# A change to a kernel

A Trainium2 kernel in raw Bass. Each change is traced through the code before it is run; then its result is given, and at the end why.

## The inputs

The reference program's inputs, by name, type and shape:

~~~text
x: float32 [16, 128, 256]
ctx_2048: float32 [16, 128, 256]
mask_BxS2_ff1: float32 [16, 128]
L0_attn_Wq: float32 [256, 256]
L0_attn_bq: float32 [256]
L0_attn_Bq: float32 [16, 256]
L0_attn_Aq: float32 [256, 16]
L0_attn_Wk: float32 [256, 256]
L0_attn_bk: float32 [256]
L0_attn_Bk: float32 [16, 256]
L0_attn_Ak: float32 [256, 16]
L0_attn_Wv: float32 [256, 256]
L0_attn_bv: float32 [256]
L0_attn_Bv: float32 [16, 256]
L0_attn_Av: float32 [256, 16]
L0_attn_Wo: float32 [256, 256]
L0_attn_bo: float32 [256]
L0_attn_Bo: float32 [16, 256]
L0_attn_Ao: float32 [256, 16]
L0_xattn_ssm_kernel: float32 [16, 256]
L0_xattn_D: float32 [16]
L0_ffn_W: float32 [256, 256]
L0_ffn_gate_w: float32 [8, 256]
L0_ffn_A: float32 [8, 16, 256]
L0_ffn_B: float32 [8, 256, 16]
L1_attn_W_K: float32 [16, 128, 256]
L1_attn_W_Q: float32 [16, 128, 256]
L1_attn_W_V: float32 [16, 128, 256]
L1_attn_W_O: float32 [256, 2048]
L1_xattn_Wq: float32 [256, 256]
L1_xattn_bq: float32 [256]
L1_xattn_Wk: float32 [256, 256]
L1_xattn_bk: float32 [256]
L1_xattn_Wv: float32 [256, 256]
L1_xattn_bv: float32 [256]
L1_xattn_Wqf: float32 [64, 16]
L1_xattn_Wkf: float32 [64, 16]
L1_xattn_Wo: float32 [256, 256]
L1_xattn_bo: float32 [256]
L1_ffn_sim_matrix: float32 [256, 32]
L1_ffn_gates: float32 [32]
L1_ffn_w_q: float32 [32, 64, 256]
L1_ffn_w_k: float32 [32, 64, 256]
L1_ffn_w_v: float32 [32, 64, 256]
L1_ffn_o_weights: float32 [32, 64, 256]
~~~

## The kernel

This version passes the check below. Parts that the changes do not touch are left out, as marked.

~~~python
from collections import namedtuple
from contextlib import ExitStack
import concourse.bass as bass
from concourse import mybir
F32 = mybir.dt.float32
F32R = mybir.dt.float32r
ALU = mybir.AluOpType
ACT = mybir.ActivationFunctionType
AX = mybir.AxisListType.X
P = 128
NB = 16
G = 4
NG = NB // G
D = 256
DC = D // P
# ... lines 16 to 19 left out
Event = namedtuple("Event", "sem base")
def reached(eng, event, count):
    eng.wait_ge(event.sem, event.base + count)
class Chain:
    def __init__(self, eng, sem, it, per, base=0):
        self.eng, self.sem, self.it, self.per, self.n, self.base = eng, sem, it, per, 0, base
    def done(self, ins):
        self.n += 1
        ins.then_inc(self.sem, 1)
        self.eng.wait_ge(self.sem, self.base + self.it * self.per + self.n)
    def close(self):
        assert self.n == self.per, (self.n, self.per)
def product(nc, out, a, b, start, stop):
    nc.tensor.matmul(out, a[0], b[0], start=start, stop=False, skip_group_check=True)
    nc.tensor.matmul(out, a[0], b[1], start=False, stop=False, skip_group_check=True)
    return nc.tensor.matmul(out, a[1], b[0], start=False, stop=stop, skip_group_check=True)
# ... lines 36 to 42 left out
    def event(self, name):
        return self.finished.pop(0) if self.finished else Event(self.sem(name), 0)
# ... lines 45 to 51 left out
class Norm:
# ... lines 53 to 61 left out
        sem = lambda n: nc.alloc_semaphore(name=f"norm_{n}")
        self.s_chain = sem("chain")
# ... lines 64 to 69 left out
    def enter_stage(self, stage, split_stages, banks):
        self.base, self.split_base, self.banks = stage * NG, split_stages * NG, banks
    def done(self, it):
        return it + (self.base + 1)
# ... lines 74 to 78 left out
    def vector_stats(self, dve, it, g=None):
# ... lines 80 to 82 left out
        chain = Chain(dve, self.s_chain, self.base + it, 2)
# ... lines 84 to 91 left out
        nc.vector.tensor_scalar(self.rstd[:], self.meanvar[:, :, 1], EPS, None, ALU.add).then_inc(self.s_var, 1)
# ... lines 93 to 97 left out
    def vector_variance(self, dve, it):
        nc = self.nc
        dve.wait_ge(self.s_chain, 2 * (self.base + it) + 1)
# ... lines 101 to 104 left out
        dve.wait_ge(self.s_chain, 2 * (self.base + it) + 2)
        nc.vector.tensor_scalar(self.rstd[:], self.meanvar[:, :, 1], EPS, None, ALU.add).then_inc(self.s_var, 1)
    def vector_apply_half(self, dve, it, g, half):
        if half == 0:
            dve.wait_ge(self.s_pool, self.done(it))
        for j in (2 * half, 2 * half + 1):
            last = self.nc.vector.tensor_scalar(self.xn[:, j, :], self.pr.x[:, g * G + j, :], self.meanvar[:, j, 0:1],
                                                self.rstd[:, j:j + 1], ALU.subtract, ALU.mult)
        if half == 1:
            last.then_inc(self.s_xn, 1)
    def vector_apply(self, dve, it, g=None):
# ... lines 116 to 119 left out
        for j in range(G):
            last = nc.vector.tensor_scalar(self.xn[:, j, :], x[:, g * G + j, :], self.meanvar[:, j, 0:1],
                                           self.rstd[:, j:j + 1], ALU.subtract, ALU.mult)
# ... lines 123 to 149 left out
def lora_attention(pr, ctx):
    nc, io, x, banks = pr.nc, pr.io, pr.x, pr.banks
    H, HD, R = 16, 16, 16
    RG = 4
# ... lines 154 to 158 left out
    sem = lambda n: pr.sem(f"la_{n}")
# ... lines 160 to 174 left out
    NP, NS = 3, 4
# ... lines 176 to 243 left out
    def gpsimd_program(pool):
# ... lines 245 to 248 left out
        def add_bias(t, j):
            pool.wait_ge(norm.s_xn, norm.done(t))
            own = x[:, t * G + j, :]
            nc.gpsimd.tensor_tensor(own, own, out_bias[:], ALU.add).then_inc(xb_ok, 1)
        def normalise(n):
            pool.wait_ge(r_ok, n + 1)
            own = prob[:, n % NP]
            nc.gpsimd.tensor_tensor(own, own, rsum[:, n % NS, :].unsqueeze(2).to_broadcast([P, 4, P]), ALU.mult)\
# ... lines 257 to 278 left out
    def tensor_program(pe, ahead):
        norm.enter_stage(0, 0, b_p)
        def q_or_k(t, m, n, bank, done, parts=range(DC)):
# ... lines 282 to 286 left out
        def values(t, half, bank, parts=range(2)):
# ... lines 288 to 321 left out
        def weigh(n):
# ... lines 323 to 328 left out
            for s in range(4):
                last = nc.tensor.matmul(b_v[VW * s:VW * s + VW, r // 2 * P:r // 2 * P + P],
                                        v[:, t % 2, j, head(r, s), :], probT[:, n % 2, s, :],
                                        start=(r == 0), stop=(r == RG - 1), skip_group_check=True)
# ... lines 333 to 399 left out
        def keep_busy(count):
            for _ in range(count):
                nc.tensor.matmul(b_t[:, 0:D], lora_b[:, 0:P], lora_a[:, :], start=True, stop=True)
# ... lines 403 to 408 left out
        keep_busy(8)
# ... lines 410 to 412 left out
        keep_busy(3)
# ... lines 414 to 421 left out
        for c in range(DC):
            last = nc.tensor.matmul(b_t[:, 0:D], v_bias[:, c:c + 1].to_broadcast([P, P]), w_raw[:, 3, c, :],
# ... lines 424 to 457 left out
    def scalar_program(act):
# ... lines 459 to 482 left out
        def exps(n):
            act.wait_ge(max_ok, n + 1)
            wait(act, t_ps, n - NP + 1)
            for s in range(4):
                last = nc.scalar.activation(prob[:, n % NP, s, :], b_s[n % RG][:, s * P:(s + 1) * P], ACT.Exp,
                                            bias=negmax[:, n % NS, s:s + 1],
                                            accum_out=sums[:, n % NS, s:s + 1])
# ... lines 490 to 554 left out
    def vector_program(dve, ahead):
        norm.enter_stage(0, 0, b_p)
        def row_max(n):
            dve.wait_ge(s_ps, n + 1)
            nc.vector.tensor_reduce(negmax[:, n % NS, :], b_s[n % RG][:, :].rearrange("p (s k) -> p s k", s=4),
                                    AX, ALU.max, negate=True).then_inc(max_ok, 1)
# ... lines 561 to 572 left out
        def update(b):
            dve.wait_ge(xb_ok, b + 1)
            dve.wait_ge(o_ps, b + 1)
            nc.vector.tensor_tensor(x[:, b, :], b_p[1][:, 0:D], x[:, b, :], ALU.add).then_inc(x_ok, 1)
# ... lines 577 to 606 left out
        def fold(n):
            dve.wait_ge(w_ps, 1)
            nc.vector.scalar_tensor_tensor(w_raw[:, n], b_s[n][:, :].rearrange("p (c o) -> p c o", c=DC),
                                           LORA, w_raw[:, n], ALU.mult, ALU.add).then_inc(w_f32, 1)
# ... lines 611 to 627 left out
        for e in range(2):
            ins = nc.vector.tensor_scalar(q_bias[:, e, :], qk_bias[:, 0, :], parity[:, e:e + 1], None, ALU.mult)
# ... lines 630 to 641 left out
        nc.vector.tensor_tensor(out_bias[:], b_t[:, 0:D], out_bias[:], ALU.add).then_inc(bias_ok, 1)
# ... lines 643 to 677 left out
def conv_piece(pr, i, d, half):
    own = conv_input(pr, i)[:, half]
    return pr.nc.gpsimd.tensor_tensor(pr.kk[i % 2][:, half, :, OFF[d]:OFF[d] + CONV_C - d], own[:, :, 0:CONV_C - d],
                                      own[:, :, d:CONV_C], ALU.mult)
def conv_head(pr, i, h, bank):
# ... lines 683 to 686 left out
    pr.nc.tensor.matmul(lo, same, early, start=True, stop=True, skip_group_check=True)
    pr.nc.tensor.matmul(hi, same, late, start=True, stop=False, skip_group_check=True)
    return pr.nc.tensor.matmul(hi, across, early, start=False, stop=True, skip_group_check=True)
# ... lines 690 to 692 left out
def add_skip(pr, h):
    pr.nc.vector.scalar_tensor_tensor(pr.toep[:, h, 0:P], pr.anti[:], pr.skip[:, h:h + 1], pr.toep[:, h, 0:P],
                                      ALU.mult, ALU.add).then_inc(pr.skip_ok, 1)
# ... lines 696 to 698 left out
def linear_attention(pr, sb, mix):
    nc, io, x, banks = pr.nc, pr.io, pr.x, pr.banks
    H, HD, F = 16, 16, 64
    RG = 4
# ... lines 703 to 705 left out
    event = lambda n: pr.event(f"li_{n}")
    norm = pr.norm
    K, V, Q, O = range(4)
# ... lines 709 to 713 left out
    mask = sb("li_mask", [P, NB])
# ... lines 715 to 744 left out
    chain_s = event("vector_chain")
# ... lines 746 to 766 left out
    def sync_program(sp):
        sp.wait_ge(pr.wide_u_ps, 2 * (NG - 1))
        for t, src in ((bqk[:], io["li_bqk"]), (wf[:], io["li_wf"]), (mask[:], io["li_mask"]),
# ... lines 770 to 788 left out
    def gpsimd_program(pool):
        norm.enter_stage(4, 2, [b_p] * 2)
        def add_bias(t):
            pool.wait_ge(norm.s_xn, norm.done(t))
            for j in range(G):
                own = x[:, t * G + j, :]
                ins = nc.gpsimd.tensor_tensor(own, own, out_bias[:], ALU.add)
# ... lines 796 to 1008 left out
    def scalar_program(act):
        norm.enter_stage(4, 2, [b_p] * 2)
        def keep_query_features(t, m):
            reached(act, qf_ps, DC * t + m + 1)
            for r in range(RG):
                ins = nc.scalar.activation(qp[:, t % 2, RG * m + r, :], b_f[:, r, :], ACT.Relu)
            ins.then_inc(qf_ok.sem, 1)
        def keep_first_query_features():
            reached(act, qf_ps, 2)
            for r in range(2, RG):
                ins = nc.scalar.activation(qp[:, 0, RG + r, :], FIRST_BANKS[r], ACT.Relu)
# ... lines 1020 to 1084 left out
    def vector_program(dve):
# ... lines 1086 to 1091 left out
        def keep_values(n):
            reached(dve, v_ps, n + 1)
            wait(dve, kv_ps, n - 1)
            nc.vector.tensor_tensor(va[:, n % 2, :, 0:HD], b_v[:, 0:D].rearrange("p (h d) -> p h d", h=H),
                                    v_bias[:].rearrange("p (h d) -> p h d", h=H), ALU.add).then_inc(v_ok.sem, 1)
        def keep_key_features(n):
            reached(dve, kf_ps, n + 1)
            wait(dve, kv_ps, n - 1)
            nc.vector.tensor_scalar(kp[:, n % 2].rearrange("p (m r) f -> p r m f", m=DC),
                                    b_f[:, :, 0:D].rearrange("p r (m f) -> p r m f", m=DC), 0.0, mask[:, n:n + 1],
                                    ALU.max, ALU.mult).then_inc(kf_ok.sem, 1)
        def divide(n, chain):
            reached(dve, den_ok, n + 1)
            chain.done(nc.vector.reciprocal(rden[:], den[:]))
            nc.vector.tensor_tensor(o[:, n % 2].rearrange("p c t -> p (c t)"), b_nd[:, 0:D], rden[:], ALU.mult)\
                .then_inc(o_ok.sem, 1)
        def update(n):
            reached(dve, xb_ok, n // G + 1)
            reached(dve, o_ps, n + 1)
            nc.vector.tensor_tensor(x[:, n, :], out_bank(n), x[:, n, :], ALU.add).then_inc(x_ok.sem, 1)
        chain = Chain(dve, chain_s.sem, 0, NB, chain_s.base)
        keep_first_query_features()
        reached(dve, loaded, 16 * NLOAD)
        reached(dve, clear, 3)
        keep_key_features(0)
        keep_values(0)
        norm.lo_chunk(dve, 1, 0, b_p, *norm.xT)
        keep_values(1)
        for n in range(NB):
            g, j = divmod(n, G)
            t = g + 1
            if n + 1 < NB:
                keep_key_features(n + 1)
            if VALUES_AHEAD[n]:
                keep_values(n + 2)
            if t + 1 < NG and j == 3:
                norm.lo_chunk(dve, t + 1, 0, b_p, *norm.xT)
            if 0 < n < NB - 1:
                update(n - 1)
            if n == NB - 2:
                reached(dve, x_ok, n)
                mix.vector_tail_stats(0)
                mix.vector_tail_stats(1)
                mix.vector_tail_var(dve, 0, 2, 1)
            if n == NB - 1:
                dve.wait_ge(norm.s_tr, DC * norm.done(NG + 2))
                mix.vector_tail_apply(dve, 0, 2, 1)
            if n in MIX_STATS:
                part, half = MIX_STATS[n]
                reached(dve, x_ok, G * part + 2 * half + 2)
                norm.vector_stats_half(dve, NG + part, part, half)
                if half == 1:
                    norm.vector_variance(dve, NG + part)
            divide(n, chain)
            if n + 2 < NB and not VALUES_AHEAD[n]:
                keep_values(n + 2)
            if t < NG and j == 0:
                norm.lo_chunk(dve, t, 1, b_p, *norm.xT)
            if t + 1 < NG and j == 1:
                norm.vector_stats(dve, t + 1)
            if t + 1 < NG and j == 2:
                norm.vector_apply(dve, t + 1)
            if n == SETUP_AT:
                mix.vector_setup(dve)
            if n == LENGTH_AT:
                mix.vector_length(dve)
            if n in MIX_APPLY:
                part = MIX_APPLY[n]
                if part > 0:
                    dve.wait_ge(norm.s_tr, DC * norm.done(NG + part - 1))
                norm.vector_apply(dve, NG + part)
        update(NB - 2)
        reached(dve, x_ok, NB - 1)
        mix.vector_tail_stats(2)
        mix.vector_tail_var(dve, 2, 3, 2)
        update(NB - 1)
        reached(dve, x_ok, NB)
        mix.vector_tail_stats(3)
        mix.vector_tail_var(dve, 3, 4, 3)
        mix.vector_tail_apply(dve, 2, 3, 2)
        mix.vector_tail_sums(dve, 0, 2, 1)
        mix.vector_tail_apply(dve, 3, 4, 3)
        chain.close()
    Programs = namedtuple("Programs", "sync gpsimd_early gpsimd tensor_early tensor_keys tensor scalar_early scalar "
                                      "vector_early vector")
    return Programs(sync_program, gpsimd_early, gpsimd_program, tensor_early, tensor_keys, tensor_program,
                    scalar_early, scalar_program, vector_early, vector_program)
class ExpertMix:
    E, H, K = 32, 64, 16
    RG = P // E
    LOW = -3e38
    PARTS = ((0, 4), (4, 8), (8, 12), (12, 14), (14, 16))
    H_BANKS, OUT_BANKS = (0, 1, 2, 3, 2), (4, 6, 0, 4, 6)
    H_BY = ((0, 1), (1, 1), (0, 2), (0, 3), (0, 4))
    def __init__(self, pr):
        nc = pr.nc
        self.nc, self.pr = nc, pr
        event = lambda n: pr.event(f"em_{n}")
        self.loaded, self.w_loaded, self.const_ok = event("loaded"), event("w_loaded"), event("consts")
        self.kept = event("input_kept")
        self.s_stats, self.s_aggr, self.s_var = event("tail_stats"), event("tail_aggr"), event("tail_var_ready")
        self.s_rstd, self.s_xn, self.s_tr = event("tail_rstd_ready"), event("tail_xn_ready"), event("tail_xT_in_psum")
        self.rep_tail, self.rep_ok = event("rep_of_the_tail"), event("rep_ready")
# ... lines 1195 to 1200 stand in the diff
        self.v_ok = [event("mix_v_kept_act"), event("mix_v_kept_vec")]
        self.o_ok = [event("mix_o_kept_act"), event("mix_o_kept_vec")]
        self.h_ps, self.h_ok = event("hT_in_psum"), [event("hT_kept_act"), event("hT_kept_vec")]
        self.out_ps, self.x_ok, self.stored = event("out_in_psum"), event("x_updated"), event("stored")
        self.chain_s, self.setup_s = event("vector_chain"), event("setup_chain")
    def allocate(self, ctx):
        nc, E, RG = self.nc, self.E, self.RG
        sb = lambda n, shape, dt=F32: ctx.enter_context(nc.sbuf_tensor(f"em_{n}", shape, dt))
        self.w = sb("w", [P, 2, 4096])
        self.xT = sb("xT", [P, DC, NB, P])
        self.rep = sb("rep", [P, DC, NB])
        self.rep2 = sb("rep2", [P, DC, NB])
        self.stats = sb("stats", [P, G, 6])
        self.meanvar = sb("meanvar", [P, G, 2])
        self.rstd = sb("rstd", [P, G])
        self.xn = self.pr.norm.xn
        self.simT = sb("simT", [E, D])
        self.simT2 = sb("simT2", [E, D])
        self.sim_len = sb("sim_len", [E, 1])
        self.sim = sb("sim", [P, DC, E])
        self.gates = sb("gates", [NB, E])
        self.sig = sb("sig", [NB, E])
        self.row_group = sb("row_group", [P, 2 * RG])
        self.ones = sb("ones", [P, NB])
        self.repn = sb("repn", [NB, 1])
        self.logit = sb("logit", [NB, E])
        self.gated = sb("gated", [NB, E])
        self.weight = sb("weight", [NB, E])
        self.act_mask = sb("act_mask", [NB, E])
        self.best = sb("best", [NB, 2, 8])
        self.left = sb("left", [NB, 2, E])
        self.small = sb("small", [NB, 4])
        self.route = sb("route", [NB, RG, E])
        self.routeT = sb("routeT", [P, 2, RG, NB])
    def share(self, kt32, qp):
        self.wvT = kt32[:].rearrange("p c b t -> p (c b t)").rearrange("p (c b r h) -> p c b r h", c=DC, b=NB, r=2)
        flat = qp[:].rearrange("p t n -> p (t n)")
        half = NB * P
        self.wo = flat[:, 0:half].rearrange("p (b d) -> p b d", b=NB)
        self.hT = flat[:, half:2 * half].rearrange("p (b t) -> p b t", b=NB)
    def sync_loads(self, sp):
        io = self.pr.io
        sp.dma_start(self.simT[:], io["em_simT"]).then_inc(self.loaded.sem, 16)
        sp.dma_start(self.gates[:], io["em_gates"]).then_inc(self.loaded.sem, 16)
        sp.dma_start(self.row_group[:], io["em_row_group"]).then_inc(self.loaded.sem, 16)
    def sync_stores(self, sp):
        x, out = self.pr.x, self.pr.io["out"]
        for g in range(NG):
            for b in range(G * g, G * g + G, 2):
                reached(sp, self.x_ok, 2 * g + 2 if g < NG - 1 else b // 2 + 1)
                sp.dma_start(out[b:b + 2].rearrange("b t d -> t b d"), x[:, b:b + 2, :]).then_inc(self.stored.sem, 16)
        reached(sp, self.stored, 16 * NB // 2)
    def gpsimd_setup(self, pool):
        self.nc.gpsimd.memset(self.ones[:], 1.0).then_inc(self.const_ok.sem, 1)
        reached(pool, self.rn_in, 1)
        self.nc.gpsimd.tensor_tensor(self.sim_len[:], self.sim_len[:], self.pr.minus_half[0:self.E, 0:1], ALU.pow)\
            .then_inc(self.rn_ok.sem, 1)
    def gpsimd_finish(self, pool):
        half = self.pr.minus_half
        for n, (first, last) in enumerate(((0, 2), (2, 3), (3, 4))):
            own = self.rstd[:, first:last]
            reached(pool, self.s_var, n + 1)
            self.nc.gpsimd.tensor_tensor(own, own, half[:, first:last], ALU.pow).then_inc(self.s_rstd.sem, 1)
        reached(pool, self.rn_in, 2)
        self.nc.gpsimd.tensor_tensor(self.repn[:], self.repn[:], half[0:NB, 0:1], ALU.pow).then_inc(self.rn_ok.sem, 1)
    def vector_setup(self, dve):
        nc = self.nc
        reached(dve, self.loaded, 16 * 3)
        chain = Chain(dve, self.setup_s.sem, 0, 2, self.setup_s.base)
        chain.done(nc.vector.tensor_tensor(self.simT2[:], self.simT[:], self.simT[:], ALU.mult))
        nc.vector.tensor_reduce(self.sim_len[:], self.simT2[:], AX, ALU.add).then_inc(self.rn_in.sem, 1)
        reached(dve, self.sig_in, 1)
        chain.done(nc.vector.tensor_scalar(self.sig[:], self.sig[:], 1.0, None, ALU.add))
        chain.close()
        nc.vector.reciprocal(self.sig[:], self.sig[:]).then_inc(self.setup_s.sem, 1)
    def vector_length(self, dve):
        nc = self.nc
        reached(dve, self.rn_ok, 1)
        nc.vector.tensor_scalar(self.simT[:], self.simT[:], self.sim_len[:, 0:1], None, ALU.mult)\
            .then_inc(self.simn_ok.sem, 1)
    def vector_tail_stats(self, j):
        self.nc.vector.bn_stats(self.stats[:, j, :], self.pr.x[:, NB - G + j, :]).then_inc(self.s_stats.sem, 1)
    def vector_tail_var(self, dve, first, last, n):
        reached(dve, self.s_stats, last)
        for j in range(first, last):
            ins = self.nc.vector.bn_aggr(self.meanvar[:, j, :], self.stats[:, j, :])
        ins.then_inc(self.s_aggr.sem, 1)
        reached(dve, self.s_aggr, n)
        self.nc.vector.tensor_scalar(self.rstd[:, first:last], self.meanvar[:, first:last, 1], EPS, None, ALU.add)\
            .then_inc(self.s_var.sem, 1)
    def vector_tail_apply(self, dve, first, last, n):
        reached(dve, self.s_rstd, n)
        for j in range(first, last):
            ins = self.nc.vector.tensor_scalar(self.xn[:, j, :], self.pr.x[:, NB - G + j, :],
                                               self.meanvar[:, j, 0:1], self.rstd[:, j:j + 1],
                                               ALU.subtract, ALU.mult)
        ins.then_inc(self.s_xn.sem, 1)
    def tail_bank(self, first, last):
        bank = self.pr.banks[{0: 2, 2: 3, 3: 5}[first]]
        return bank[:, 0:DC * (last - first) * P].rearrange("p (c b t) -> p c b t", c=DC, b=last - first)
    def tensor_tail_turn(self, pe, first, last, n):
        bank = self.tail_bank(first, last)
        reached(pe, self.s_xn, n)
        for c in range(DC):
            for j in range(first, last):
                ins = self.nc.tensor.transpose(bank[:, c, j - first, :], self.xn[:, j, c * P:(c + 1) * P],
                                               self.pr.ident[:])
        ins.then_inc(self.s_tr.sem, 1)
    def vector_tail_sums(self, dve, first, last, n):
        reached(dve, self.s_tr, n)
        at = NB - G + first
        self.nc.vector.tensor_reduce(self.rep[:, :, at:at + last - first], self.tail_bank(first, last), AX, ALU.add)\
            .then_inc(self.rep_tail.sem, 1)
    def v_banks(self, n):
        c, half = divmod(n, 2)
        own = self.pr.banks[n].rearrange("p (h g b) -> p h g b", h=8, g=self.RG)
        for r in range(2):
            out = self.wvT[:, c, :, r].rearrange("p b (g h) -> p h g b", g=self.RG)[:, 8 * half:8 * half + 8]
            yield out, own
    def o_bank(self, n):
        out = self.wo.rearrange("p b (q i) -> p i q b", q=self.RG)[:, 8 * n:8 * n + 8]
        return out, self.pr.banks[4 + n].rearrange("p (i q b) -> p i q b", i=8, q=self.RG)
    def h_bank(self, n):
        first, last = self.PARTS[n]
        own = self.pr.banks[self.H_BANKS[n]][:, 0:(last - first) * P]
        return self.hT[:, first:last, :], own.rearrange("p (b t) -> p b t", b=last - first)
    def mix(self, bank, m, w):
        route = self.routeT[:].rearrange("p r g b -> p (r g b)")
        width = 2 if m < 7 else 1
        return self.nc.tensor.matmul(bank[:, m * 64:(m + width) * 64], w, route[:, 0:width * 64], start=True,
                                     stop=True, skip_group_check=True)
    def tensor_sim(self, pe, bank):
        E = self.E
        reached(pe, self.simn_ok, 1)
        for c in range(DC):
            last = self.nc.tensor.transpose(bank[:, c * E:(c + 1) * E], self.simT[:, c * P:(c + 1) * P],
                                            self.pr.ident[0:E, 0:E])
        last.then_inc(self.simT_ps.sem, 1)
    def tensor_program(self, pe):
        nc, pr, banks = self.nc, self.pr, self.pr.banks
        E, H = self.E, self.H
        ident, xT, rep = pr.ident, self.xT, self.rep
        def keep_busy(count, width=512):
            for _ in range(count):
                nc.tensor.matmul(banks[1][:, 0:width], self.w[:, 0, 0:P], self.w[:, 0, 0:width], start=True, stop=True)
        keep_busy(2)
        self.tensor_tail_turn(pe, 2, 3, 2)
        self.tensor_tail_turn(pe, 3, 4, 3)
        keep_busy(1)
# ... lines 1350 to 1363 stand in the diff
            .then_inc(self.rT_ps.sem, 1)
        reached(pe, self.kept, 3 * DC + 3)
        reached(pe, self.rT_ok, 1)
        for n in range(4):
            c, half = divmod(n, 2)
            for m in range(8):
                at = (8 * half + m) * D + c * P
                last = self.mix(banks[n], m, self.w[:, 0, at:at + P])
            last.then_inc(self.v_ps.sem, 1)
        for n in range(4):
            for m in range(8):
                at = (8 * n + m) * P
                last = self.mix(banks[4 + n], m, self.w[:, 1, at:at + P])
            last.then_inc(self.o_ps.sem, 1)
        def inputs(n):
            first, last_b = self.PARTS[n]
            for b in range(first, last_b):
                at = (b - first) * P
                for c in range(DC):
                    last = nc.tensor.matmul(banks[self.H_BANKS[n]][:, at:at + P],
                                            self.wvT[:, c, b].rearrange("p r h -> p (r h)"), xT[:, c, b, :],
                                            start=(c == 0), stop=(c == DC - 1))
            last.then_inc(self.h_ps.sem, 1)
        def outputs(n):
            first, last_b = self.PARTS[n]
            reached(pe, self.h_ok[self.H_BY[n][0]], self.H_BY[n][1])
            for b in range(first, last_b):
                at = (b - first) * P
                for half in range(2):
                    rows = slice(H * half, H * half + H)
                    last = nc.tensor.matmul(banks[self.OUT_BANKS[n] + half][:, at:at + P], self.hT[rows, b, :],
                                            self.wo[rows, b, :], start=True, stop=True)
            last.then_inc(self.out_ps.sem, 1)
        for part in self.v_ok:
            reached(pe, part, 2)
        inputs(0)
        inputs(1)
        for part in self.o_ok:
            reached(pe, part, 2)
        outputs(0)
        inputs(2)
        outputs(1)
        inputs(3)
        outputs(2)
        reached(pe, self.h_ok[0], 2)
        inputs(4)
        reached(pe, self.x_ok, 2)
        outputs(3)
        reached(pe, self.x_ok, 4)
        outputs(4)
    def scalar_setup(self, act):
        reached(act, self.loaded, 16 * 3)
        self.nc.scalar.activation(self.sig[:], self.gates[:], ACT.Exp, scale=-1.0).then_inc(self.sig_in.sem, 1)
    def scalar_keep(self, act, it, g, c):
        norm = self.pr.norm
        act.wait_ge(norm.s_tr, DC * (norm.done(it) - 1) + c + 1)
        for j in range(G):
            last = self.nc.scalar.activation(self.xT[:, c, g * G + j, :], norm.banks[c][:, j * P:(j + 1) * P],
                                             ACT.Identity, accum_out=self.rep[:, c, g * G + j:g * G + j + 1])
        last.then_inc(self.kept.sem, 1)
    def scalar_sim(self, act, bank):
        reached(act, self.simT_ps, 1)
        self.nc.scalar.copy(self.sim[:], bank[:, 0:DC * self.E].rearrange("p (c e) -> p c e", c=DC))\
            .then_inc(self.sim_ok.sem, 1)
    def scalar_program(self, act):
        nc, banks = self.nc, self.pr.banks
        for n, (first, last) in enumerate(((0, 2), (2, 3), (3, 4))):
            reached(act, self.rep_tail, n + 1)
# ... lines 1432 to 1437 stand in the diff
            for out, own in self.v_banks(n):
                last = nc.scalar.copy(out, own)
            last.then_inc(self.v_ok[0].sem, 1)
        for n in (0, 2):
            reached(act, self.o_ps, n + 1)
            nc.scalar.copy(*self.o_bank(n)).then_inc(self.o_ok[0].sem, 1)
        for n in (0, 2, 3, 4):
            reached(act, self.h_ps, n + 1)
            nc.scalar.copy(*self.h_bank(n)).then_inc(self.h_ok[0].sem, 1)
    def vector_program(self, dve):
        nc, x, banks = self.nc, self.pr.x, self.pr.banks
# ... lines 1449 to 1484 stand in the diff
        nc.vector.tensor_tensor(
            self.routeT[:].rearrange("p r g b -> p (r g) b"),
            banks[7][:, 0:NB].unsqueeze(1).to_broadcast([P, 2 * RG, NB]),
            self.row_group[:].unsqueeze(2).to_broadcast([P, 2 * RG, NB]), ALU.mult)\
            .then_inc(self.rT_ok.sem, 1)
        for n in (1, 3):
            reached(dve, self.v_ps, n + 1)
            for out, own in self.v_banks(n):
                last = nc.vector.tensor_copy(out, own)
            last.then_inc(self.v_ok[1].sem, 1)
        for n in (1, 3):
            reached(dve, self.o_ps, n + 1)
            nc.vector.tensor_copy(*self.o_bank(n)).then_inc(self.o_ok[1].sem, 1)
        def keep_inputs(n):
            reached(dve, self.h_ps, n + 1)
            nc.vector.tensor_copy(*self.h_bank(n)).then_inc(self.h_ok[1].sem, 1)
        def add_outputs(n):
            first, last = self.PARTS[n]
            count, at = last - first, self.OUT_BANKS[n]
            reached(dve, self.out_ps, n + 1)
            if count == G:
                for half in range(2):
                    own = x[:, first:last, P * half:P * half + P]
                    nc.vector.tensor_tensor(own, banks[at + half].rearrange("p (b d) -> p b d", b=G), own, ALU.add)\
                        .then_inc(self.x_ok.sem, 1)
            else:
                own = x[:, first:last, :].rearrange("p b (h d) -> p h b d", h=2)
                nc.vector.tensor_tensor(own, self.pr.psum[:, at:at + 2, 0:count * P]
                                        .rearrange("p h (b d) -> p h b d", b=count), own, ALU.add)\
                    .then_inc(self.x_ok.sem, 1)
        keep_inputs(1)
        for n in range(5):
            add_outputs(n)
def stage_both_layers(pr, layer, lora):
    nc, io, x, banks = pr.nc, pr.io, pr.x, pr.banks
    H, HD = 16, 128
    VH = WIDE_HEADS
    SCALE = HD ** -0.5
    E, R, TOP, ALPHA = 8, 16, 2, 16.0
    W = D + E * R + E
    b_p, b_s, b_t, b_z, b_o = banks[0:2], banks[2:4], banks[4], banks[5], banks[6:8]
    CH, C = CONV_H, CONV_C
    b_n, b_c, b_x = banks[0:2], banks[2:4], banks[4:8]
    b_first = [banks[n] for n in (2, 3, 0, 1)]
    with ExitStack() as ctx:
        sb = lambda n, shape, dt=F32: layer.enter_context(nc.sbuf_tensor(f"wa_{n}", shape, dt))
        sem = lambda n: pr.sem(f"wa_{n}")
        norm = pr.norm
        xT = norm.xT
        cT, yq = pr.cT, pr.yq
        xe = pr.xe
        le_w, le_u = pr.le_w32, pr.le_u32
        v = sb("v", [P, 2, G, VH * HD])
        z = (sb("z_hi", [P, 2, GT], F32R), sb("z_lo", [P, 2, GT], F32R))
        causal = sb("causal", [P, P])
        q = sb("q", [P, 2, GT])
        k = sb("k", [P, 2, GT])
        negmax = sb("negmax", [P, 2, G])
        sums = sb("sums", [P, 2, G])
        rsum = sb("rsum", [P, 2, G])
        prob = sb("prob", [P, 2, G, P])
        probT = sb("probT", [P, 2, G, P])
        h_logit = pr.h_or_w[:, 0:G * (E * R + E)].rearrange("p (b n) -> p b n", b=G)
        h, logit = h_logit[:, :, 0:E * R], h_logit[:, :, E * R:E * R + E]
        hT = xe[:, 0, :]
        nbias = sb("nbias", [P, G])
        stat = sb("stat", [P, 4, G])
        gate = sb("gate", [P, G, E])
        left = sb("left", [P, G, E])
        top = sb("top", [P, G, E])
        rank = sb("rank", [P, G, E])
        LOW, NO_LOGIT = -3.0e38, 3.0e38
        lora_sync, lora_gpsimd, lora_tensor, lora_scalar, lora_vector = lora
        kk_ok, sq_ok = sem("kk_ready"), sem("kk_squares")
        c_ps, c_ok = sem("conv_in_psum"), sem("conv_ready")
        yq_ok, slot_ps, cx_ok = sem("yq_ready"), sem("slot_turned"), sem("x_of_conv_updated")
        new_ps, nbias_ok = sem("first_experts_in_psum"), sem("nbias_ready")
        loaded = sem("masks_loaded")
        w_in = [sem(f"weights_loaded{n}") for n in range(H // VH)]
        w_hi, w_ok = sem("weights_hi"), sem("weights_ready")
# ... lines 1565 to 1572 left out
        chain_s, gate_s = sem("vector_chain"), sem("gating_chain")
# ... lines 1574 to 1639 left out
        def _(pool):
# ... lines 1641 to 1647 left out
            def normalise(n, s):
                pool.wait_ge(r_ok, BASE + n + 1)
                nc.gpsimd.tensor_tensor(prob[:, s], prob[:, s], rsum[:, s, :].unsqueeze(2).to_broadcast([P, G, P]),
                                        ALU.mult).then_inc(prob_ok, 1)
# ... lines 1652 to 1682 left out
        def _(pe):
# ... lines 1684 to 1691 left out
            def sum_slot(i, s):
# ... lines 1693 to 1695 left out
                for j in range(G):
                    for half in range(CONV_HALF):
                        first = (half * G + j) * CH
                        bank = b_x[2 * (i % 2) + j // 2]
                        last = nc.tensor.matmul(
# ... lines 1701 to 1703 left out
                            skip_group_check=True)
                last.then_inc(slot_ps, 1)
            def experts_main(g, j, bank):
                for c in range(DC):
                    last = nc.tensor.matmul(bank[:, 0:W], xe[:, c, j * P:(j + 1) * P], le_w[:, c, :],
                                            start=(c == 0), stop=(c == DC - 1), skip_group_check=True)
                last.then_inc(m_ps, 1)
            def first_residual(j):
                pe.wait_ge(h_ok, j + 1)
                nc.tensor.matmul(b_first[j][:, 0:D], pr.ident[:], x[:, j, :], start=False, stop=False,
                                 skip_group_check=True)
            def first_up(j):
                nc.tensor.matmul(b_first[j][:, 0:D], hT[:, j * P:(j + 1) * P], le_u[:], start=False, stop=True,
                                 skip_group_check=True).then_inc(new_ps, 1)
            def keep_busy(count):
                for _ in range(count):
                    nc.tensor.matmul(b_z[:, 0:W], pr.ident[:], le_w[:, 0, :], start=True, stop=True,
                                     skip_group_check=True)
# ... lines 1722 to 1918 left out
            keep_busy(1)
# ... lines 1920 to 1922 left out
            keep_busy(2)
# ... lines 1924 to 1938 left out
        def _(act):
# ... lines 1940 to 1979 left out
            def exps(n, s):
                act.wait_ge(max_ok, BASE + n + 1)
                for j in range(G):
                    last = nc.scalar.activation(prob[:, s, j, :], prob[:, s, j, :], ACT.Exp,
                                                bias=negmax[:, s, j:j + 1], scale=SCALE,
                                                accum_out=sums[:, s, j:j + 1])
# ... lines 1986 to 2072 left out
        def _(dve):
            per_e = lambda t: t.unsqueeze(2).to_broadcast([P, G, E])
            GATE_OPS = 7
            def add_sums(i):
                dve.wait_ge(slot_ps, (i + 1) * C)
                for half in range(2):
                    own = x[:, i * G + 2 * half:i * G + 2 * half + 2, :]
                    nc.vector.tensor_tensor(own, b_x[2 * (i % 2) + half][:, :].rearrange("p (j d) -> p j d", j=2), own,
                                            ALU.add).then_inc(cx_ok, 2)
            def slot(i, s):
# ... lines 2083 to 2086 left out
                ins = nc.vector.tensor_tensor(yq[:, s, :, s:C], yv[:, :, OFF[s]:OFF[s] + C - s], qv[:, :, 0:C - s],
                                              ALU.mult)
                if s > 0:
                    d = C - s
                    ins = nc.vector.tensor_tensor(yq[:, s, :, 0:s], yv[:, :, OFF[d]:OFF[d] + s], qv[:, :, d:C],
                                                  ALU.mult)
                ins.then_inc(yq_ok, 1)
            def first_stats():
                chain = Chain(dve, norm.s_chain, norm.base + of_wide(0), 2)
# ... lines 2096 to 2104 left out
                nc.vector.tensor_scalar(norm.rstd[:], norm.meanvar[:, :, 1], EPS, None, ALU.add)\
                    .then_inc(norm.s_var, 1)
            def first_bias():
                dve.wait_ge(norm.s_pool, norm.done(of_wide(0)))
                nc.vector.scalar_tensor_tensor(nbias[:], norm.meanvar[:, :, 0], -1.0, norm.rstd[:], ALU.mult,
                                               ALU.mult).then_inc(nbias_ok, 1)
            def keep_main(g, j, bank):
                own = x[:, g * G + j, :]
                dve.wait_ge(h_ok, g * G + j + 1)
                nc.vector.tensor_tensor(own, bank[:, 0:D], own, ALU.add).then_inc(main_ok, 1)
# ... lines 2115 to 2120 left out
            def gate_best(g, chain):
                dve.wait_ge(h_ok, (g + 1) * G)
                for j in range(G):
                    last = nc.vector.max(top[:, j, :], logit[:, j, :])
                chain.done(last)
                nc.vector.tensor_tensor(gate[:], logit[:], per_e(top[:, :, 0]), ALU.subtract).then_inc(d_ok, 1)
                chain.done(nc.vector.memset(top[:, :, TOP:E], NO_LOGIT))
                for j in range(G):
                    last = nc.vector.match_replace(left[:, j, :], top[:, j, :], logit[:, j, :], LOW)
                chain.done(last)
            def gate_rank(g, chain):
                dve.wait_ge(e_ok, g + 1)
                chain.done(nc.vector.scalar_tensor_tensor(rank[:], left[:], LOW / 2, gate[:], ALU.is_lt, ALU.mult))
                chain.done(nc.vector.tensor_reduce(stat[:, 0, :], rank[:], AX, ALU.add))
                chain.done(nc.vector.reciprocal(stat[:, 1, :], stat[:, 0, :]))
                chain.done(nc.vector.scalar_tensor_tensor(rank[:], rank[:], ALPHA, per_e(stat[:, 1, :]), ALU.mult,
                                                          ALU.mult))
                chain.close()
            def weigh_h(g):
                own = h.rearrange("p j (e r) -> p j e r", e=E)
                nc.vector.tensor_tensor(own, own, rank[:].unsqueeze(3).to_broadcast([P, G, E, R]), ALU.mult)\
                    .then_inc(hw_ok, 1)
            def add_up(g, half, bank):
                own = x[:, g * G + 2 * half:g * G + 2 * half + 2, :]
                dve.wait_ge(u_ps, 2 * (g - 1) + half + 1)
                nc.vector.tensor_tensor(own, bank[:, :].rearrange("p (j n) -> p j n", j=2), own, ALU.add)\
                    .then_inc(u_ok, 1)
            def row_max(n, s, chain):
                dve.wait_ge(s_ps, BASE + n + 1)
                dve.wait_ge(t_ps, BASE + n - 1)
                nc.vector.tensor_tensor(prob[:, s], b_s[s][:, :].rearrange("p (j k) -> p j k", j=G),
                                        causal[:].unsqueeze(1).to_broadcast([P, G, P]), ALU.add)\
                    .then_inc(masked_ok, 1)
                dve.wait_ge(masked_ok, BASE + n + 1)
                chain.done(nc.vector.tensor_reduce(negmax[:, s, :], prob[:, s], AX, ALU.max))
                nc.vector.tensor_scalar(negmax[:, s, :], negmax[:, s, :], -SCALE, None, ALU.mult)\
# ... lines 2157 to 2192 left out
            def group(it, last):
                chain = Chain(dve, chain_s, it, H)
                chain.n = 1
                gating = Chain(dve, gate_s, it + 1, GATE_OPS)
# ... lines 2197 to 2230 left out
                for j in range(G):
                    nc.vector.tensor_tensor(x[:, it * G + j, :], b_o[j // 2][:, (j % 2) * D:(j % 2) * D + D],
                                            x[:, it * G + j, :], ALU.add).then_inc(x_ok, 1)
# ... lines 2234 to 2263 left out
            gating = Chain(dve, gate_s, 0, GATE_OPS)
# ... lines 2265 to 2289 left out
            first = Chain(dve, chain_s, 0, 1)
# ... lines 2291 to 2338 left out
def build(nc, io, stages):
    pr = Program(nc, io)
    with ExitStack() as ctx:
        pr.x = ctx.enter_context(nc.sbuf_tensor("x", [P, NB, D], F32))
        pr.ident = ctx.enter_context(nc.sbuf_tensor("ident", [P, P], F32))
        pr.wait_slot = ctx.enter_context(nc.sbuf_tensor("wait_slot", [1, 1], F32))
        pr.minus_half = ctx.enter_context(nc.sbuf_tensor("minus_half", [P, G], F32))
        pr.psum = ctx.enter_context(nc.psum_tensor("bank", [P, 8, 512], F32))
        pr.banks = [pr.psum[:, n, :] for n in range(8)]
# ... lines 2348 to 2426 left out
~~~

## The check

Each version is built for the chip and then run in the instruction-level simulator with its race detector on. The run must end, and the outputs must be finite and agree with the reference within bounds. A version can fail by a data race, a semaphore race, a deadlock, NaN or inf, wrong values, a read of memory that it has not written, or a refusal by the build. The simulator fills memory that was never written with NaN and refuses most reads of bytes that still belong to an earlier tile.

## Change 1, to the kernel above

~~~diff
--- before.py
+++ after.py
@@ -1195,6 +1195,8 @@
         self.rn_in, self.rn_ok = event("norms_in"), event("rnorms_ready")
         self.simn_ok, self.simT_ps, self.sim_ok = event("sim_of_length_one"), event("sim_in_psum"), event("sim_ready")
         self.sig_in, self.aff_ps = event("gate_exps"), event("affinity_in_psum")
+        self.gated_ok = event("gated_ready")
+        self.r2_ps = event("norms_in_psum")
         self.exp_in, self.exp_ok = event("exp_in"), event("exp_ready")
         self.r_ok, self.rT_ps, self.rT_ok = event("routing_ready"), event("routingT_in_psum"), event("routingT_ready")
         self.v_ps, self.o_ps = event("mix_v_in_psum"), event("mix_o_in_psum")
@@ -1350,14 +1352,14 @@
         reached(pe, self.const_ok, 1)
         reached(pe, self.sim_ok, 1)
         reached(pe, self.rep_ok, 1)
-        aff, r2 = banks[4][0:NB, 0:E], banks[4][0:NB, E:E + 1]
+        aff, r2 = banks[4][0:NB, 0:E], banks[3][0:NB, 0:1]
         for c in range(DC):
-            nc.tensor.matmul(r2, self.rep2[:, c, :], self.ones[:, 0:1], start=(c == 0), stop=(c == DC - 1))
+            last = nc.tensor.matmul(r2, self.rep2[:, c, :], self.ones[:, 0:1], start=(c == 0), stop=(c == DC - 1))
+        last.then_inc(self.r2_ps.sem, 1)
         for c in range(DC):
-            last = nc.tensor.matmul(aff, rep[:, c, :], self.sim[:, c, :], start=(c == 0), stop=(c == DC - 1),
-                                    skip_group_check=True)
+            last = nc.tensor.matmul(aff, rep[:, c, :], self.sim[:, c, :], start=(c == 0), stop=(c == DC - 1))
         last.then_inc(self.aff_ps.sem, 1)
-        keep_busy(4)
+        keep_busy(3)
         keep_busy(3, P)
         reached(pe, self.r_ok, 1)
         nc.tensor.transpose(banks[7][:, 0:NB], self.route[:].rearrange("p r e -> p (r e)"), ident[0:NB, 0:NB])\
@@ -1432,6 +1434,8 @@
             at = NB - G + first
             nc.scalar.copy(self.xT[:, :, at:at + last - first, :], self.tail_bank(first, last)).then_inc(self.kept.sem, 1)
         reached(act, self.exp_in, 1)
+        nc.scalar.activation(self.gated[:], self.logit[:], ACT.Relu).then_inc(self.gated_ok.sem, 1)
+        reached(act, self.gated_ok, 1)
         nc.scalar.activation(self.weight[:], self.gated[:], ACT.Exp, bias=self.small[:, 0:1]).then_inc(self.exp_ok.sem, 1)
         for n in (0, 2):
             reached(act, self.v_ps, n + 1)
@@ -1449,36 +1453,35 @@
         E, RG = self.E, self.RG
         logit, gated, mask, weight = self.logit, self.gated, self.act_mask, self.weight
         best, left, small = self.best, self.left, self.small
-        chain = Chain(dve, self.chain_s.sem, 0, 12, self.chain_s.base)
+        chain = Chain(dve, self.chain_s.sem, 0, 10, self.chain_s.base)
         self.vector_tail_sums(dve, 2, 3, 2)
         self.vector_tail_sums(dve, 3, 4, 3)
         reached(dve, self.kept, 3 * DC)
         reached(dve, self.rep_tail, 3)
         nc.vector.tensor_tensor(self.rep2[:], self.rep[:], self.rep[:], ALU.mult).then_inc(self.rep_ok.sem, 1)
+        reached(dve, self.r2_ps, 1)
+        nc.vector.tensor_copy(self.repn[:], banks[3][0:NB, 0:1]).then_inc(self.rn_in.sem, 1)
         reached(dve, self.aff_ps, 1)
-        nc.vector.tensor_copy(self.repn[:], banks[4][0:NB, E:E + 1]).then_inc(self.rn_in.sem, 1)
         reached(dve, self.rn_ok, 2)
         reached(dve, self.setup_s, 3)
         chain.done(nc.vector.scalar_tensor_tensor(logit[:], banks[4][0:NB, 0:E], self.repn[:, 0:1], self.sig[:],
                                                   ALU.mult, ALU.subtract))
         chain.done(nc.vector.max(best[:, 0, :], logit[:]))
-        nc.vector.tensor_scalar(gated[:], logit[:], 0.0, None, ALU.max)
         nc.vector.tensor_scalar(small[:, 0:1], best[:, 0, 0:1], 0.0, -1.0, ALU.max, ALU.mult).then_inc(self.exp_in.sem, 1)
         nc.vector.tensor_scalar(small[:, 1:2], best[:, 0, 0:1], 0.0, None, ALU.is_le)
         chain.done(nc.vector.match_replace(left[:, 0, :], best[:, 0, :], logit[:], self.LOW))
         chain.done(nc.vector.max(best[:, 1, :], left[:, 0, :]))
-        nc.vector.tensor_scalar(mask[:], gated[:], 0.0, None, ALU.is_gt)
+        nc.vector.tensor_scalar(mask[:], logit[:], 0.0, None, ALU.is_gt)
         chain.done(nc.vector.match_replace(left[:, 1, :], best[:, 1, :], left[:, 0, :], self.LOW))
         chain.done(nc.vector.tensor_scalar(left[:, 0, :], left[:, 1, :], self.LOW / 2, small[:, 1:2],
                                            ALU.is_lt, ALU.mult))
         chain.done(nc.vector.tensor_tensor(mask[:], mask[:], left[:, 0, :], ALU.max))
         reached(dve, self.exp_ok, 1)
-        chain.done(nc.vector.tensor_tensor(weight[:], weight[:], mask[:], ALU.mult))
-        chain.done(nc.vector.tensor_reduce(small[:, 2:3], weight[:], AX, ALU.add))
+        chain.done(nc.vector.scalar_tensor_tensor(weight[:], weight[:], 1.0, mask[:], ALU.mult, ALU.mult,
+                                                  accum_out=small[:, 2:3]))
         chain.done(nc.vector.reciprocal(small[:, 3:4], small[:, 2:3]))
-        chain.done(nc.vector.tensor_scalar(weight[:], weight[:], small[:, 3:4], None, ALU.mult))
-        chain.done(nc.vector.tensor_tensor(self.route[:], weight[:].unsqueeze(1).to_broadcast([NB, RG, E]),
-                                           mask[:].unsqueeze(1).to_broadcast([NB, RG, E]), ALU.mult))
+        chain.done(nc.vector.tensor_scalar(self.route[:], weight[:].unsqueeze(1).to_broadcast([NB, RG, E]),
+                                           small[:, 3:4], None, ALU.mult))
         chain.close()
         dve.sem_inc(self.r_ok.sem, 1)
         reached(dve, self.rT_ps, 1)
~~~

### Trace

**Step 1, the hunks.**
- Constructor: events `gated_ok` and `r2_ps` are taken between `aff_ps` and `exp_in`, so later `event()` calls draw from a shifted list.
- PE: `r2` moves from `banks[4][0:NB, E:E+1]` to `banks[3][0:NB, 0:1]`; its last matmul increments `r2_ps`; the `aff` matmuls lose `skip_group_check`; `keep_busy(4)` becomes 3.
- Scalar: `gated = Relu(logit)` after `exp_in`, increment and wait on `gated_ok`, then the Exp.
- DVE: chain 12 to 10; the `repn` copy reads bank 3 after `r2_ps`; the gated max goes; `mask` is taken from `logit`; the weight product and its sum are fused with `accum_out`; `route` is a tensor_scalar on a broadcast `weight`.

**Step 2, chain count.** The `done` calls are logit, max, match_replace, max, match_replace, is_lt, mask max, fused product, reciprocal, route: 10. `close()` asserts 10 and agrees. The last wait covers `route` before `dve.sem_inc(self.r_ok.sem, 1)`.

**Step 3, gated on Scalar.** Who writes `logit` before the Relu reads it? The first `chain.done` waits for the logit write on DVE, and the instruction that increments `exp_in` comes after that wait. Scalar waits `exp_in` 1, so the write is ordered. DVE only reads `logit` afterwards. The Relu result is read by Exp after `reached(act, self.gated_ok, 1)`, so the same-engine dependency is also covered. No other printed instruction touches `gated`. The operands are SBUF [16,32] fp32, legal on ScalarE.

**Step 4, algebra.** The old mask was `max(logit,0) > 0`, which equals `logit > 0`. `mask` is 0 or 1, since `left[:,0]` is an is_lt result times an is_le result. The old route was weight*mask/sum*mask; the second mask factor is redundant. The fused op gives weight*1*mask, with its accumulator intended as the row sum in `small[:, 2:3]`. How the builder selects the reduction for this instruction is not in the printed code, and the Trainium skill does not say; a small doubt stays. `mask` is complete at chain step 7, and `weight` after `exp_ok`. The reciprocal reads `small[:, 2:3]` after `chain.done`, and the route reads `small[:, 3:4]` after step 9.

**Step 5, r2 semaphores.** PE emits two r2 matmuls (c = 0, 1), start on the first and stop on the second, and increments `r2_ps` once. DVE waits 1, copies [16,1] to `repn`, and increments `rn_in` to 2. GpSimd answers with `rn_ok` 2. PE continues to `aff` without waiting on DVE, so there is no cycle. The PE writes to bank 4 and the DVE read of bank 3 are in different banks. `aff` alone is now in bank 4, with start at c = 0 and stop at c = 1; no second group shares the region.

**Step 6, who else holds bank 3 when r2 is written?** `tail_bank` maps `{0: 2, 2: 3, 3: 5}`. The tail (2,3) therefore lies in bank 3, columns 0:256, on all 128 partitions. Its users are:
- PE `tensor_tail_turn(pe, 2, 3, 2)`, the writer, two transposes;
- DVE `vector_tail_sums(dve, 2, 3, 2)`, a reader that increments `rep_tail` to 2;
- Scalar, loop trip n=1: `reached(act, self.rep_tail, 2)` then `nc.scalar.copy(self.xT[:, :, at:at + 1, :], self.tail_bank(2, 3))`, which increments `kept`.

The r2 matmul writes partitions 0 to 15, column 0, of that region. The PE order against the transposes is program order. The DVE sum finishes before `rep_tail` 3 is accepted by DVE, and so before `rep_ok`. The remaining question is the Scalar copy.

**Step 7, the Scalar copy traced.** `kept` gets 3*DC = 6 from `scalar_keep` over three groups, then 7, 8 and 9 from the three tail copies (banks 2, 3, 5). The copy of bank 3 makes it 8. PE before r2 waits for `const_ok`, `sim_ok` and `rep_ok`:
- `const_ok` comes from a GpSimd memset.
- `sim_ok` comes from `scalar_sim`, which is not called in the mix `scalar_program`, whose printed body begins with the tail loop; its call site is in left-out code. An increment from an instruction before the loop proves nothing about the tail copies.
- `rep_ok` comes from the DVE rep2 product, which waits `kept` at 3*DC = 6 and `rep_tail` 3. A value of 6 is reached before any tail copy; `rep_tail` is incremented by DVE itself.

None of these needs `kept` at 8. The wait that would cover it, `reached(pe, self.kept, 3 * DC + 3)`, stands after r2, aff, the busy matmuls and the route transpose. It guards the later `mix(banks[n], ...)` writes to banks 0 to 3.

**Step 8, can the two run together?** Once DVE has summed bank 3, `rep_tail` is 2 and the Scalar copy of bank 3 may start, possibly behind the copy of bank 2. DVE independently sums bank 5, squares `rep` ([128, 32]) and signals `rep_ok`; PE then writes r2. No path leads from the Scalar copy's completion to that write. If r2 lands first, `xT` takes a wrong element in column 0 on partitions 0 to 15. Even if the bytes differed, a TensorE write and a ScalarE read in one bank and quadrant is the collision described under the Trainium skill's PSUM page. Previously r2 went to bank 4, which no tail copy touches.

**Step 9, the DVE read of r2.** `tensor_copy(self.repn[:], banks[3][0:NB, 0:1])` also reads bank 3, while the same Scalar copy is unordered against it; reader against reader on one bank and quadrant is a second conflict of the same kind. The later PE `mix` into bank 3 waits `rT_ok`, downstream of `repn`, so that side closes.

**Step 10, remaining places.** `keep_busy` writes bank 1 only, and one matmul fewer removes no wait. The shifted `event()` assignments depend on the left-out `finished` list and cannot be settled here. The broadcast route operand is a read with step 0, three dims, legal as a read.

**Step 11, weighing.** The certain missing order is between the Scalar tail copy of bank 3 and the PE r2 write, met before aff or routing. The accumulator reduction and the event shift are only possible faults, and the reduction comes later. The forecast is a data race on PSUM bank 3.

Verdict before the run: it fails with a data race (chance of passing: 6 in 100).

### Result

The version failed with a data race.

~~~text
PsumBankConflict: PSUM bank conflict (core 0): PE WRITE(bank) and the earlier Activation READ(bank) both use PSUM bank 3, partitions 0-31, and nothing orders them: the earlier instruction is Activation instruction #1052 and engine PE is only synchronized with Activation instructions through #1050.
Prior Instruction I-9925 : ACT TensorCopy wait:S[la_probs_ready]>=66 out=[dt.float32@em_xT_set+1792:[[4096, 128], [2048, 2], [1, 128]]] in=[dt.float32@bank_set+1536:[[4096, 128], [1, 256]]]  update:S[la_k_ready]++1
Current Instruction I-7844 :  PE Matmult wait:S[la_probsT_in_psum]>=65 out=[dt.float32@bank_set+1536:[[4096, 16], [1, 1]]] in=[dt.float32@em_ones_set:[[16, 128], [1, 1]], dt.float32@em_rep2_set:[[32, 128], [1, 16]]] start_tensor_calc=True stop_tensor_calc=False tile_size=(128, 32) tile_position=(0, 0) 
~~~

## Trying a fix

Step 7 found this fault. I-9925 (#1052) is the tail copy out of bank 3; I-7844 is the first `r2` matmul, writing there on partitions 0-15. PE knows Activation only through #1050. A `kept` wait at 8, `3 * DC + 2`, is missing.

~~~diff
--- before.py
+++ after.py
@@ -1353,4 +1353,5 @@
         reached(pe, self.sim_ok, 1)
         reached(pe, self.rep_ok, 1)
+        reached(pe, self.kept, 3 * DC + 2)
         aff, r2 = banks[4][0:NB, 0:E], banks[3][0:NB, 0:1]
         for c in range(DC):
~~~

Count 8 includes the bank 3 copy, so PE writes after it, and DVE reads after `r2_ps`, ordered through PE. The ninth increment follows the eighth on Scalar, so it is safe. The tail copies wait only for `rep_tail`, which needs nothing from this part of PE, so no cycle arises. What stays open is the unproven reduction of `accum_out` and the shifted events, either of which the first fault may have hidden. Chance of passing: 77 in 100.

The patched version passed the check.

The run confirms that ordering PE after the Scalar copy of bank 3 removes the race; the patched version was not run on a chip. The patch cures the fault. It gives up overlap: `r2` and `aff` now wait for the tail copies of banks 2 and 3, though `aff` lies in bank 4. Issuing `aff` first, then the wait and `r2`, would keep `aff` free of that wait; that order was not run. The pass exercised `accum_out` and the new events only together.

## Why change 1 failed

The deciding rule, in the Trainium skill's PSUM page, is that two engines need an order on one bank and quadrant, whichever bytes they touch. Before the change a separate bank protected r2 from the tail copies, so no wait had to. By that page an overlap on a chip raises `PSUM_COLLISION` and can corrupt the read, and an early r2 write would also enter `xT`: harm, not run.

The trace in hindsight. The forecast of the data race was right. Steps 6 to 8 decided it: they named the other user of the bank, compared the counts and placed the existing wait behind r2.

Step 9's second conflict, DVE's `repn` copy against the same Scalar read, is real by the PSUM page, which includes reads against reads. The patched version closes it with the same wait, because DVE waits `r2_ps`, which PE now raises after that read.

The patched version keeps `accum_out` and the two extra events, so step 4's doubt about the row sum and step 10's about the event list are settled for this check. Steps 7 and 10 rested in part on left-out lines: the calls of `scalar_sim` and `scalar_keep`, and the `finished` list. The patch's count of 8 also rests on those `scalar_keep` calls, which bring `kept` to 6 before the tail copies; the printed waits at `3 * DC` and `3 * DC + 3` agree with it.

To carry over. When a matmul output moves to another PSUM bank, list every read and write by another engine in the same bank and quadrant. For each, find the waits that order it with the new write, and with the reads of the new output that run on a different engine. A wait that stands after the write, or one whose count is met before the earlier read is done, does not put that read before the write.
